# A change to a kernel

A Trainium2 kernel in raw Bass. Each change is traced through the code before it is run; then its result is given, and at the end why.

## The inputs

The reference program's inputs, by name, type and shape:

~~~text
L0_attn_x: float32 [4, 1024, 256]
L0_attn_wq: float32 [256, 256]
L0_attn_bq: float32 [256]
L0_attn_wk: float32 [256, 256]
L0_attn_bk: float32 [256]
L0_attn_wv: float32 [256, 256]
L0_attn_bv: float32 [256]
L0_attn_wo: float32 [256, 256]
L0_attn_bo: float32 [256]
L0_ffn_sg_w: float32 [512, 256]
L0_ffn_su_w: float32 [512, 256]
L0_ffn_sd_w: float32 [256, 512]
L0_ffn_router_w: float32 [8, 256]
L0_ffn_routing_bias: float32 [8]
L0_ffn_wg: float32 [8, 512, 256]
L0_ffn_wu: float32 [8, 512, 256]
L0_ffn_wd: float32 [8, 256, 512]
L1_attn_Wq: float32 [256, 256]
L1_attn_bq: float32 [256]
L1_attn_Wk: float32 [256, 64]
L1_attn_bk: float32 [64]
L1_attn_Wv: float32 [256, 64]
L1_attn_bv: float32 [64]
L1_attn_Wo: float32 [256, 256]
L1_attn_bo: float32 [256]
L1_ffn_gate_w: float32 [8, 256]
L1_ffn_W1: float32 [8, 384, 256]
L1_ffn_W2: float32 [8, 256, 192]
L1_ffn_Ws1: float32 [768, 256]
L1_ffn_Ws2: float32 [256, 384]
~~~

## The kernel

This version passes the check below. Parts that the changes do not touch are left out, as marked.

~~~python
import concourse.bass as bass
from concourse import mybir
from contextlib import ExitStack, contextmanager
F32 = mybir.dt.float32
F32R = mybir.dt.float32r
BF16 = mybir.dt.bfloat16
I32 = mybir.dt.int32
ALU = mybir.AluOpType
ACT = mybir.ActivationFunctionType
AX = mybir.AxisListType
P = 128
B, N, D = 4, 1024, 256
T = B * N // P
TB = N // P
KD = D // P
# ... lines 16 to 18 left out
NKV, GROUPS = 4, 4
def ge(eng, sem, value):
    if not (isinstance(value, int) and value <= 0):
        eng.wait_ge(sem, value)
def tiles(eng, n, unroll, step):
    for u in range(unroll):
        step(u, u)
    if n > unroll:
        with eng.Fori(1, n // unroll) as k:
            for u in range(unroll):
                step(k * unroll + u, u)
class Core:
    def __init__(self, nc, ctx):
# ... lines 32 to 34 left out
        self.mean_var = ctx.enter_context(nc.sbuf_tensor("mean_var", [P, T, 2], F32))
        self.rstd = ctx.enter_context(nc.sbuf_tensor("rstd", [P, T], F32))
        self.minus_half = ctx.enter_context(nc.sbuf_tensor("minus_half", [P, T], F32))
        self.ident = ctx.enter_context(nc.sbuf_tensor("ident", [P, P], F32))
        Phase.psum = ctx.enter_context(nc.psum_tensor("psum", [P, 8 * 512], F32))
class Phase:
    def __init__(self, nc, name):
        self.nc, self.name, self.ctx, self.next_bank = nc, name, ExitStack(), 0
# ... lines 43 to 46 left out
    def sb(self, name, shape, dt=F32):
        return self.ctx.enter_context(self.nc.sbuf_tensor(f"{self.name}_{name}", shape, dt))
    def ps(self, banks=1):
        first, self.next_bank = self.next_bank, self.next_bank + banks
        return self.psum[:, first * 512:(first + banks) * 512]
    def sem(self, name):
        sem = self.nc.alloc_semaphore(f"{self.name}_{name}")
        self.taken_semaphores.append(sem)
        return sem
# ... lines 56 to 62 left out
    def block(self):
        return self.nc.Block()
def constants(core):
    nc = core.nc
    with Phase(nc, "const") as ph:
        zeroed = ph.sem("zeroed")
        with ph.block() as block:
            @block.gpsimd
            def _(pool):
                nc.gpsimd.memset(core.minus_half[:, :], -0.5)
                nc.gpsimd.memset(core.ident[:, :], 0.0).then_inc(zeroed, 1)
                pool.wait_ge(zeroed, 1)
                nc.gpsimd.affine_select(out=core.ident[:, :], in_=core.ident[:, :], compare_op=ALU.not_equal,
                                        fill=1.0, base=0, pattern=[[-1, P]], channel_multiplier=1).then_inc(zeroed, 1)
                pool.wait_ge(zeroed, 2)
def split_weights(core, name, parts):
    nc = core.nc
    with Phase(nc, name) as ph:
# ... lines 81 to 86 left out
        with ph.block() as block:
            @block.sync
            def _(sp):
                for i, (src, _, _) in enumerate(parts):
                    ge(sp, low_done, i - 1)
                    sp.dma_start(staged(i), src).then_inc(loaded[i % 2], 16)
            @block.scalar
            def _(act):
                for i, (_, high, _) in enumerate(parts):
                    act.wait_ge(loaded[i % 2], 16 * (i // 2 + 1))
                    nc.scalar.activation(high, staged(i), ACT.Copy).then_inc(high_done, 1)
            @block.vector
            def _(dve):
                for i, (_, high, low) in enumerate(parts):
                    dve.wait_ge(high_done, i + 1)
                    nc.vector.tensor_tensor(low, staged(i), high.bitcast(F32), ALU.subtract).then_inc(low_done, 1)
class Stats:
    def __init__(self, ph, name):
# ... lines 105 to 111 left out
    def aggregate(self, dve, at, n, times, mean, factor):
# ... lines 113 to 119 left out
        nc.vector.tensor_scalar(mean, mean, factor, None, ALU.mult).then_inc(self.mean_done, 1)
        nc.vector.scalar_tensor_tensor(out=spread, in0=spread, scalar=0.25, in1=spread, op0=ALU.mult,
                                       op1=ALU.mult).then_inc(self.summed, 1)
# ... lines 123 to 125 left out
    def rstd(self, pool, out, at, n, times, minus_half, eps_added, done):
# ... lines 127 to 129 left out
        nc.gpsimd.tensor_scalar(var, var, EPS, 1.0, ALU.add, ALU.mult).then_inc(eps_added, 1)
# ... lines 131 to 140 left out
            def _(sp):
                for b in range(B):
                    sp.dma_start(core.x[:, b * TB:(b + 1) * TB, :], x_dram[b, :, :, :]).then_inc(x_in[b], 16)
            @block.vector
            def _(dve):
                for b in range(B):
                    dve.wait_ge(x_in[b], 16)
                    for i in range(b * TB, (b + 1) * TB):
                        nc.vector.bn_stats(stats.halves[:, i, :], core.x[:, i, :]).then_inc(x_stats, 1)
                dve.wait_ge(x_stats, T)
                stats.aggregate(dve, 0, T, 0, core.mean_var[:, :, 0], 0.5)
            @block.gpsimd
            def _(pool):
                stats.rstd(pool, core.rstd[:, :], 0, T, 0, core.minus_half[:, :], eps_added, rstd_done)
def residual(core, name, gather=None, project=None, out_dram=None, follow=None):
    nc = core.nc
    G = 4
    NG = T // G
    LAG = 3
    with Phase(nc, name) as ph:
# ... lines 161 to 165 left out
        if gather is not None:
            r, y_rows = gather
            rows = y_rows.rearrange("j p d -> (j p) d")
            got = ph.sb("got", [P, 2, G, 2, D])
            came = [[ph.sem(f"came{j}{t}") for t in range(G)] for j in range(2)]
# ... lines 171 to 184 stand in the diff
        if out_dram is not None:
            stored = ph.sem("stored")
        follower = follow(ph) if follow is not None else None
        STEPS = NG + 2 if follower is None else NG + LAG + 1
        WHOLE = 2
        before_of = {}
        def steps(eng, step):
            if follower is not None:
# ... lines 193 to 203 left out
        with ph.block() as block:
            @block.sync
            def _(sp):
                if project is not None:
                    sp.dma_start(bias[:, :], bias_row).then_inc(bias_in, 16)
# ... lines 209 to 217 left out
            def _(pool):
# ... lines 219 to 222 left out
                for g in range(NG + 2 if follower is None else NG + 3):
                    if gather is not None and g < NG:
                        ge(pool, added, (g - 1) * G)
                        for t in range(G):
                            for c in range(2):
                                pool.indirect_dma_start(
                                    got[:, g % 2, t, c, :], None, rows,
                                    bass.IndirectOffsetOnAxis(ap=r.slots[:, g * G + t, c:c + 1], axis=0))\
                                    .then_inc(came[g % 2][t], 16)
                    if follower is not None and g >= 3:
                        x_stats_of.rstd(pool, core.rstd[:, (g - 3) * G:(g - 2) * G], (g - 3) * G, G, g - 3,
                                        core.minus_half[:, 0:G], x_eps, rstd_x_done)
                    if 2 <= g < NG + 2:
                        y_stats_of.rstd(pool, rstd_y[:, (g - 2) * G:(g - 1) * G], (g - 2) * G, G, g - 2,
                                        core.minus_half[:, 0:G], y_eps, rstd_y_done)
                if out_dram is None and follower is None:
# ... lines 239 to 260 stand in the diff
                    for k in range(KD):
                        for at, wt in ((at_high, wo_high), (at_low, wo_high), (at_high, wo_low)):
# ... lines 263 to 273 stand in the diff
                    act.wait_ge(bias_in, 16)
                    nc.scalar.activation(bias_parts[0][:, :], bias[:, :], ACT.Copy).then_inc(bias_high, 1)
                    act.wait_ge(ones_set, 1)
                    nc.scalar.activation(ones_r[:, :], ones[:, :], ACT.Copy).then_inc(ones_kept, 1)
                def keep(i, j):
                    act.wait_ge(projected, i + 1)
                    nc.scalar.activation(core.y[:, i, :], out_ps[j][:, 0:D], ACT.Copy).then_inc(kept, 1)
                def step(g, j):
                    peeled = isinstance(g, int)
                    following = follower is not None and not (peeled and not LAG <= g < NG + LAG)
                    for t in range(G):
# ... lines 285 to 299 stand in the diff
                            nc.scalar.activation(core.y[:, i, :], core.y[:, i, :], ACT.Identity,
                                                 bias=neg_mean[:, bass.ds(i, 1)]).then_inc(centred, 1)
                        if following:
                            follower.scalar_tile(act, g - LAG, (j - LAG) % 2, t)
                    if following:
                        follower.scalar_rest(act, g - LAG)
                steps(act, step)
            @block.vector
            def _(dve):
                if project is not None:
                    dve.wait_ge(bias_high, 1)
                    nc.vector.tensor_tensor(bias_parts[1][:, :], bias[:, :], bias_parts[0][:, :].bitcast(F32),
                                            ALU.subtract).then_inc(bias_low, 1)
                def add_gathered(g, j, before):
                    for c, done in ((0, first_added), (1, added)):
                        for t in range(G):
                            i = g * G + t
                            if c == 0:
                                dve.wait_ge(came[j][t], before * 32 + 32)
                            else:
                                dve.wait_ge(first_added, i + 1)
                            nc.vector.scalar_tensor_tensor(out=core.y[:, i, :], in0=got[:, j, t, c, :],
                                                           scalar=r.weights[:, i, c:c + 1], in1=core.y[:, i, :],
# ... lines 323 to 329 stand in the diff
                    if gather is not None:
                        dve.wait_ge(added, i + 1)
                    if project is not None:
                        dve.wait_ge(kept, i + 1)
                    nc.vector.bn_stats(y_stats_of.halves[:, i, :], core.y[:, i, :]).then_inc(y_stats, 1)
                def add(i):
                    dve.wait_ge(centred, i + 1)
                    nc.vector.scalar_tensor_tensor(out=core.x[:, i, :], in0=core.y[:, i, :],
                                                   scalar=rstd_y[:, bass.ds(i, 1)], in1=core.x[:, i, :],
                                                   op0=ALU.mult, op1=ALU.add).then_inc(x_ready, 1)
                def x_halves(i):
                    if out_dram is None:
                        dve.wait_ge(x_ready, i + 1)
                        nc.vector.bn_stats(x_stats_of.halves[:, i, :], core.x[:, i, :]).then_inc(x_stats, 1)
                def step(g, j):
                    peeled = isinstance(g, int)
                    before = before_of["k"] if not peeled else g // 2
                    following = follower is not None and not (peeled and not LAG <= g < NG + LAG)
                    forming, counting, adding = (not (peeled and g >= NG), not (peeled and not 1 <= g <= NG),
# ... lines 349 to 362 stand in the diff
                            if t == 0:
                                dve.wait_ge(rstd_y_done, g - 1)
                            add((g - 2) * G + t)
                            if t >= 1:
# ... lines 367 to 372 stand in the diff
                    if adding:
                        x_halves((g - 2) * G + G - 1)
                        if follower is not None:
                            dve.wait_ge(x_stats, (g - 1) * G)
# ... lines 377 to 382 stand in the diff
def linear_attention(core, qkv_high, qkv_low, bias_q_col, bias_kv_row, zero_dram):
    nc = core.nc
    G = 4
    GROUPS_B = TB // G
    with Phase(nc, "la") as ph:
        xhat = [ph.sb(f"xhat{j}", [P, D]) for j in range(2)]
        xt_high = [ph.sb(f"xt_high{h}", [P, KD, G * P], F32R) for h in range(GROUPS_B)]
        xt_low = [ph.sb(f"xt_low{h}", [P, KD, G * P], F32R) for h in range(GROUPS_B)]
# ... lines 391 to 404 left out
        turn_ps = [ph.ps() for j in range(2)]
# ... lines 406 to 411 left out
        s = {n: ph.sem(n) for n in ("bias_in", "ones_set", "zeroed", "zeros_out", "masks", "xhat_done", "turned",
# ... lines 413 to 419 left out
        def slots(eng, slot):
            def turn(b):
                for w in range(TB):
                    slot(b, w)
# ... lines 424 to 428 left out
        with ph.block() as block:
# ... lines 430 to 457 left out
            def _(dve):
# ... lines 459 to 461 left out
                def norm(i, j):
                    ge(dve, s["turned"], i - 1)
                    nc.vector.tensor_scalar(xhat[j][:, :], core.x[:, i, :], core.mean_var[:, i, 0:1],
                                            core.rstd[:, bass.ds(i, 1)], ALU.subtract, ALU.mult)\
                        .then_inc(s["xhat_done"], 1)
# ... lines 467 to 473 left out
                def add_bias(i, j):
                    dve.wait_ge(s["projected"], i + 1)
# ... lines 476 to 579 left out
            def _(pe):
                def turn(i, j):
                    pe.wait_ge(s["xhat_done"], i + 1)
# ... lines 583 to 586 left out
                    last.then_inc(s["turned"], 1)
                def project_kv(i, w):
# ... lines 589 to 597 left out
                    last.then_inc(s["projected"], 1)
# ... lines 599 to 643 left out
class AttentionProjections:
    G = 4
    NG = T // G
    def __init__(self, core, ph, w_high, w_low, bias_col, q_dram, k_dram, v_all):
        self.core, self.nc = core, core.nc
        self.w_high, self.w_low, self.bias_col = w_high, w_low, bias_col
        self.q_dram, self.k_dram, self.v_all = q_dram, k_dram, v_all
        G = self.G
        self.xhat = [ph.sb(f"xhat{j}", [P, D]) for j in range(2)]
        self.xt_high = [ph.sb(f"xt_high{j}", [P, KD, G * P], F32R) for j in range(2)]
        self.xt_low = [ph.sb(f"xt_low{j}", [P, KD, G * P], F32R) for j in range(2)]
        self.lin = [ph.sb(f"lin{m}", [P, G * P]) for m in range(3)]
        self.high = [ph.sb(f"high{m}", [P, G * P], F32R) for m in range(3)]
        self.low = [ph.sb(f"low{m}", [P, G * P], F32R) for m in range(3)]
        self.bias = ph.sb("bias", [P, 3])
        self.turn_ps = [ph.ps() for j in range(2)]
        self.proj_ps = [ph.ps() for m in range(3)]
        self.v_ps = ph.ps()
        self.s = {n: ph.sem(n) for n in ("bias_in", "v_cleared", "xhat_done", "turned", "xt_high", "xt_low",
                                         "projected", "linear", "part_high", "part_low", "stored", "v_turned",
                                         "v_kept")}
    def turned_tile(self, u):
# ... lines 666 to 671 stand in the diff
            sp.wait_ge(s["part_low"], g * 3 + 3)
            cols = bass.ds(g * (G * P), G * P)
            for part, source in ((0, self.high), (1, self.low)):
                for m in range(2):
# ... lines 676 to 678 left out
        tiles(sp, self.NG, 2, lambda g, u: store(g))
        sp.wait_ge(s["stored"], 96 * self.NG)
    def gpsimd_begin(self, pool):
        s, v_all = self.s, self.v_all
        self.nc.gpsimd.memset(v_all[:, :, :, :], 0.0).then_inc(s["v_cleared"], 1)
        pool.wait_ge(s["v_cleared"], 1)
        self.nc.gpsimd.memset(v_all[:, :, :, DH:DH + 1], 1.0).then_inc(s["v_cleared"], 1)
    def vector_norm(self, dve, i, j):
        core, s = self.core, self.s
        ge(dve, s["turned"], i - 1)
        self.nc.vector.tensor_scalar(self.xhat[j][:, :], core.x[:, i, :], core.mean_var[:, i, 0:1],
                                     core.rstd[:, bass.ds(i, 1)], ALU.subtract, ALU.mult).then_inc(s["xhat_done"], 1)
    def vector_tile(self, dve, g, j, u):
# ... lines 692 to 697 left out
        dve.wait_ge(s["xt_high"], i + 1)
        part = slice(u * P, (u + 1) * P)
        self.nc.vector.tensor_tensor(self.xt_low[j][:, :, part], self.turned_tile(u),
                                     self.xt_high[j][:, :, part].bitcast(F32), ALU.subtract).then_inc(s["xt_low"], 1)
    def vector_rest(self, dve, g):
        s, G, nc = self.s, self.G, self.nc
# ... lines 704 to 706 left out
        for m in range(3):
            dve.wait_ge(s["part_high"], g * 3 + (m + 1))
            nc.vector.tensor_tensor(self.low[m][:, :], self.lin[m][:, :], self.high[m][:, :].bitcast(F32),
                                    ALU.subtract).then_inc(s["part_low"], 1)
# ... lines 711 to 714 left out
    def scalar_tile(self, act, g, j, u):
        s, i = self.s, g * self.G + u
        if u == 0:
            ge(act, s["projected"], g * 3 - 3)
        act.wait_ge(s["turned"], i + 1)
        self.nc.scalar.activation(self.xt_high[j][:, :, u * P:(u + 1) * P], self.turned_tile(u), ACT.Copy)\
            .then_inc(s["xt_high"], 1)
    def scalar_rest(self, act, g):
# ... lines 723 to 728 left out
        for m in range(3):
            act.wait_ge(s["projected"], g * 3 + (m + 1))
# ... lines 731 to 733 left out
            nc.scalar.activation(self.high[m][:, :], self.lin[m][:, :], ACT.Copy).then_inc(s["part_high"], 1)
    def tensor_all(self, pe):
        core, nc, s, G = self.core, self.nc, self.s, self.G
        def group(g, j):
            for u in range(G):
                i = g * G + u
                pe.wait_ge(s["xhat_done"], i + 1)
# ... lines 741 to 744 left out
                last.then_inc(s["turned"], 1)
            pe.wait_ge(s["xt_low"], g * G + G)
            for m in range(3):
# ... lines 748 to 755 left out
                last.then_inc(s["projected"], 1)
# ... lines 757 to 763 left out
def softmax_attention(core, q_dram, k_dram, v_all, negmax_dram, o_dram):
# ... lines 765 to 769 left out
    STEPS = NKV * KT
    MAXES = HEADS * QT
    KV_MAXES = GROUPS * QT
    AHEAD = 4
    HALF = HEADS // 2
    with Phase(nc, "sa") as ph:
# ... lines 776 to 798 left out
        def maxima_beside(step):
            at = (step + AHEAD) % (STEPS // 2)
# ... lines 801 to 806 left out
        with ph.block() as block:
# ... lines 808 to 1008 left out
            def _(dve):
# ... lines 1010 to 1013 left out
                def maxima_parts(b, h, half):
                    before = b * 4 + (h * 2 + half)
# ... lines 1016 to 1059 left out
def attention_normalised(core, o_dram):
    nc = core.nc
    U = 2 * B
    with Phase(nc, "an") as ph:
        o_in = [ph.sb(f"o_in{j}", [P, 512]) for j in range(NKV)]
        recip = [ph.sb(f"recip{j}", [P, 4, GROUPS]) for j in range(NKV)]
        turn_ps = [ph.ps() for j in range(NKV)]
        loaded = [ph.sem(f"loaded{j}") for j in range(NKV)]
        s = {n: ph.sem(n) for n in ("turned", "recip_done", "done")}
        with ph.block() as block:
            @block.sync
            def _(sp):
                def unit(u, _):
                    for kv in range(NKV):
                        ge(sp, s["turned"], u * NKV + (kv - NKV + 1))
                        sp.dma_start(o_in[kv][:, :], o_dram[u, kv, :, :]).then_inc(loaded[kv], 16)
                tiles(sp, U, 1, unit)
# ... lines 1077 to 1088 left out
            def _(dve):
                def unit(u, _):
                    for kv in range(NKV):
                        dve.wait_ge(s["turned"], u * NKV + (kv + 1))
                        ps = turn_ps[kv][:, :].rearrange("p (q g c) -> p q g c", q=4, g=GROUPS)
# ... lines 1094 to 1102 left out
F16 = mybir.dt.float16
E = 8
SLOT_TILES = 2 * T + E
W_SCALE = 64.0
# ... lines 1107 to 1119 left out
            def _(sp):
                for i, (src, _, _) in enumerate(parts):
                    ge(sp, low_done, i - 1)
                    sp.dma_start(staged(i), src).then_inc(loaded[i % 2], 16)
            @block.scalar
            def _(act):
                for i, (_, high, _) in enumerate(parts):
                    act.wait_ge(loaded[i % 2], 16 * (i // 2 + 1))
                    nc.scalar.activation(high, staged(i), ACT.Copy, scale=W_SCALE).then_inc(high_done, 1)
            @block.vector
            def _(dve):
                for i, (_, high, low) in enumerate(parts):
                    dve.wait_ge(high_done, i + 1)
                    nc.vector.scalar_tensor_tensor(out=low, in0=staged(i), scalar=W_SCALE, in1=high,
                                                   op0=ALU.mult, op1=ALU.subtract).then_inc(low_done, 1)
class Weights:
    def __init__(self, ph, n, F):
        self.n, self.F, self.KF = n, F, -(-F // P)
        self.up = [ph.sb(f"up_{x}", [P, n, KD, 2 * F], F16) for x in ("high", "low")]
        self.down = [ph.sb(f"down_{x}", [P, n, self.KF, D], F16) for x in ("high", "low")]
# ... lines 1140 to 1154 left out
    def part(self, half, e, u):
        if u < 2:
            return self.up[half][:, bass.ds(e, 1), u, :].rearrange("p e f -> p (e f)")
        at = slice(0, self.KF // 2) if u == 2 else slice(self.KF // 2, self.KF)
        return self.down[half][0:self.part_shape(u)[0], bass.ds(e, 1), at, :].rearrange("p e k d -> p (e k d)")
    def parts(self, up_dram, down_dram):
        F = self.F
# ... lines 1162 to 1173 left out
def shared_expert(core, name, w, x_rows, slots_of, w_next, next_dram):
    nc = core.nc
    F, KF = w.F, w.KF
# ... lines 1177 to 1181 left out
    with Phase(nc, name) as ph:
        x_in = [ph.sb(f"x_in{j}", [P, D]) for j in range(2)]
        xt = [[ph.sb(f"xt_{x}{j}", [P, KD, P], F16) for x in ("high", "low")] for j in range(2)]
        gate = [ph.sb(f"gate{j}", [P, KF * P]) for j in range(2)]
        hidden = [ph.sb(f"hidden{j}", [P, KF * P]) for j in range(2)]
        ht = [[ph.sb(f"ht_{x}{j}", [P, KF * P], F16) for x in ("high", "low")] for j in range(2)]
# ... lines 1188 to 1202 left out
        def slots(eng, slot):
            def turn(k):
                for u in range(UNROLL):
                    slot(k, u)
# ... lines 1207 to 1214 left out
        with ph.block() as block:
            @block.sync
            def _(sp):
                for e in range(E):
                    for u in range(UNROLL):
                        ge(sp, next_low, e * UNROLL + u - 1)
                        source = w_next.part_source(*next_dram, e, u)
                        sp.dma_start(staged_part(u).rearrange("p (k f) -> p k f", k=source.shape[1]), source)\
                            .then_inc(staged[u % 2], 16)
# ... lines 1224 to 1235 left out
                def high(i, j):
                    act.wait_ge(s["x_turned"], i + 1)
                    ge(act, s["lined"], i - 1)
                    nc.scalar.activation(xt[j][0][:, :, :], xt_ps[j][:, 0:D].rearrange("p (k t) -> p k t", k=KD),
                                         ACT.Copy).then_inc(s["xt_high"], 1)
# ... lines 1241 to 1266 left out
            def _(dve):
                def norm(i, j, before):
                    ge(dve, s["x_turned"], i - 1)
                    ge(dve, sent[j], before * 32)
                    nc.vector.tensor_scalar(x_in[j][:, :], core.x[:, i, :], core.mean_var[:, i, 0:1],
                                            core.rstd[:, bass.ds(i, 1)], ALU.subtract, ALU.mult)\
                        .then_inc(s["x_ready"], 1)
                def low(i, j):
                    dve.wait_ge(s["xt_high"], i + 1)
                    ge(dve, s["lined"], i - 1)
                    nc.vector.tensor_tensor(xt[j][1][:, :, :], xt_ps[j][:, 0:D].rearrange("p (k t) -> p k t", k=KD),
                                            xt[j][0][:, :, :], ALU.subtract).then_inc(s["xt_low"], 1)
                def multiply(i, j):
# ... lines 1280 to 1322 left out
            def _(pe):
                def turn(i, j):
# ... lines 1325 to 1337 left out
                def up(out, j, column):
                    for f in range(KF):
                        at = column + f * P
# ... lines 1341 to 1363 left out
def routed_experts(core, name, w, x_rows, y_rows, expert_of):
    nc = core.nc
    F, KF = w.F, w.KF
    n = SLOT_TILES
    with Phase(nc, name) as ph:
        x_in = [ph.sb(f"x_in{j}", [P, D]) for j in range(2)]
        xt = [[ph.sb(f"xt_{x}{j}", [P, KD, P], F16) for x in ("high", "low")] for j in range(2)]
        gate = [ph.sb(f"gate{j}", [P, F]) for j in range(2)]
        hidden = [ph.sb(f"hidden{j}", [P, F]) for j in range(2)]
        ht = [[ph.sb(f"ht_{x}{j}", [P, KF, P], F16) for x in ("high", "low")] for j in range(2)]
# ... lines 1374 to 1394 left out
        with ph.block() as block:
            @block.sync
            def _(sp):
                def load(i, j):
                    ge(sp, s["x_turned"], i - 1)
                    sp.dma_start(x_in[j][:, :], x_rows[i, :, :]).then_inc(x_loaded[j], 16)
                tiles(sp, n, 2, load)
# ... lines 1402 to 1410 left out
            def _(act):
                def high(i, j):
                    act.wait_ge(s["x_turned"], i + 1)
                    ge(act, s["lined"], i - 1)
                    nc.scalar.activation(xt[j][0][:, :, :], blocks(xt_ps[:, 0:D]), ACT.Copy).then_inc(s["xt_high"], 1)
# ... lines 1416 to 1427 left out
                def pair(k):
# ... lines 1429 to 1439 left out
            def _(dve):
                def low(i, j):
                    dve.wait_ge(s["xt_high"], i + 1)
                    ge(dve, s["lined"], i - 1)
                    nc.vector.tensor_tensor(xt[j][1][:, :, :], blocks(xt_ps[:, 0:D]), xt[j][0][:, :, :],
                                            ALU.subtract).then_inc(s["xt_low"], 1)
                def multiply(i, j):
# ... lines 1447 to 1464 left out
                def pair(k):
                    for j in range(2):
                        i = k * 2 + j
                        peeled = isinstance(i, int)
# ... lines 1469 to 1481 left out
            def _(pe):
                def turn(i, j, before):
# ... lines 1484 to 1522 left out
                def pair(k):
                    e = experts(k)
                    for j in range(2):
                        i = k * 2 + j
                        peeled = isinstance(i, int)
# ... lines 1528 to 1540 left out
class Routing:
    def __init__(self, ph):
        self.logits = ph.sb("logits", [P, T, E])
        self.slots = ph.sb("slots", [P, T, 2], I32)
        self.weights = ph.sb("weights", [P, T, 2])
        self.expert_of = ph.sb("expert_of", [P, SLOT_TILES // 2, 4], I32)
def route(core, name, r, normalise, bias_row):
    nc = core.nc
    with Phase(nc, name) as ph:
# ... lines 1550 to 1557 left out
        before = ph.sb("before", [P, P])
# ... lines 1559 to 1577 left out
        with ph.block() as block:
            @block.sync
            def _(sp):
                if bias_row is not None:
                    sp.dma_start(bias[:, :], bias_row.to_broadcast([P, E])).then_inc(bias_in, 16)
            @block.gpsimd
            def _(pool):
                nc.gpsimd.memset(ones[:, :], 1.0).then_inc(masks, 1)
                nc.gpsimd.memset(before[:, :], 1.0).then_inc(masks, 1)
# ... lines 1587 to 1594 left out
            def _(pe):
                pe.wait_ge(masks, 5)
                pe.wait_ge(both_done, 1)
                flat = both[:, :, :].rearrange("p t e -> p (t e)")
                nc.tensor.matmul(rank_ps[:, 0:T * E], before[:, :], flat, start=True, stop=True)
                nc.tensor.matmul(total_ps[:, 0:T * E], ones[:, :], flat, start=True, stop=True).then_inc(counted, 1)
            @block.scalar
            def _(act):
                act.wait_ge(exp_ready, 1)
                nc.scalar.activation(expd[:, :, :], shifted[:, :, :], ACT.Exp).then_inc(exp_done, 1)
            @block.vector
            def _(dve):
# ... lines 1607 to 1630 left out
                if normalise:
                    nc.vector.tensor_scalar(shifted[:, :, :], top[:, :, :], -1.0, None, ALU.mult).then_inc(exp_ready, 1)
# ... lines 1633 to 1639 left out
                else:
                    nc.vector.tensor_tensor(shifted[:, :, :], top[:, :, :], top[:, :, 0:1].to_broadcast([P, T, E]),
                                            ALU.subtract).then_inc(exp_ready, 1)
# ... lines 1643 to 1662 left out
                then(nc.vector.tensor_scalar(starts[:, :], starts[:, :], float(P), None, ALU.mult))
                then(nc.vector.tensor_tensor(slot[:, :, :], slot[:, :, :],
                                             starts[:, :].unsqueeze(1).to_broadcast([P, T, E]), ALU.add))
                for c in range(2):
                    then(nc.vector.tensor_tensor(picked[:, :, :], chosen[c][:, :, :], slot[:, :, :], ALU.mult))
# ... lines 1668 to 1670 left out
                                             tile_iota[:, :].unsqueeze(2).to_broadcast([P, SLOT_TILES, E]), ALU.is_le))
                then(nc.vector.tensor_reduce(expert_f[:, :], passed[:, :, :], AX.X, ALU.add))
                pairs = expert_f[:, :].rearrange("p (k c) -> p k c", c=2)
                nc.vector.tensor_scalar(r.expert_of[:, :, 1:3], pairs, float(E - 1), None, ALU.min)
# ... lines 1675 to 1766 stand in the diff
            w = Weights(pw, E, F)
            with Phase(nc, name + "s") as ps:
                w_shared = Weights(ps, 1, shared_F)
                with Phase(nc, name + "l") as pl:
                    router = [pl.sb(f"router_{x}", [P, KD, E], F16) for x in ("high", "low")]
# ... lines 1772 to 1784 stand in the diff
        core = Core(nc, ctx)
        constants(core)
        x_dram = a["L0_attn_x"].rearrange("b (u p) d -> b p u d", p=P)
        out_dram = out.rearrange("b (u p) d -> b p u d", p=P)
        x_rows = nc.dram_tensor("x_rows", (SLOT_TILES, P, D), F32, kind="Internal").ap()
        y_rows = nc.dram_tensor("y_rows", (SLOT_TILES, P, D), F32, kind="Internal").ap()
        x_statistics(core, x_dram)
# ... lines 1792 to 1812 stand in the diff
                low = pw.sb("low", [P, KD, 3 * P], F32R)
                split_weights(core, "w2s", [(a["qkv1"][k * P:(k + 1) * P, :], high[:, k, :], low[:, k, :])
                                            for k in range(KD)])
                residual(core, "m0g", gather=(r, y_rows), follow=lambda phase: AttentionProjections(
                    core, phase, high, low, a["bias_qkv1"], q_dram, k_dram, v_all))
# ... lines 1818 to 1834 stand in the diff
    from concourse.bass_utils import run_bass_kernel_spmd as _run
    given = {k: _np.asarray(v) for k, v in inputs.items()}
    laid = {
# ... lines 1838 to 1841 left out
        "L0_attn_wo": given["L0_attn_wo"],
        "bias_o0": given["L0_attn_bo"][None, :],
# ... lines 1844 to 1853 left out
        "down0": given["L0_ffn_wd"].transpose(0, 2, 1),
# ... lines 1855 to 1858 left out
        "down1": given["L1_ffn_W2"].transpose(0, 2, 1),
    }
    nc = _bacc.Bacc("TRN2", target_bir_lowering=False, num_devices=1)
    arrays, args = {}, {}
    for name, v in laid.items():
        v = _np.ascontiguousarray(v)
# ... lines 1865 to 1869 stand in the diff
~~~

## The check

Each version is built for the chip and then run in the instruction-level simulator with its race detector on. The run must end, and the outputs must be finite and agree with the reference within bounds. A version can fail by a data race, a semaphore race, a deadlock, NaN or inf, wrong values, a read of memory that it has not written, or a refusal by the build. The simulator fills memory that was never written with NaN and refuses most reads of bytes that still belong to an earlier tile.

## Change 1, to the kernel above

~~~diff
--- before.py
+++ after.py
@@ -171,14 +171,15 @@
             first_added, added = ph.sem("first_added"), ph.sem("added")
         if project is not None:
             wo_high, wo_low, bias_row = project
-            at_high = [ph.sb(f"at_high{j}", [P, KD, P], F32R) for j in range(G)]
-            at_low = [ph.sb(f"at_low{j}", [P, KD, P], F32R) for j in range(G)]
+            TURNED, OUT = (G, G) if follow is None else (3, 2)
+            at_high = [ph.sb(f"at_high{j}", [P, KD, P], F32R) for j in range(TURNED)]
+            at_low = [ph.sb(f"at_low{j}", [P, KD, P], F32R) for j in range(TURNED)]
             bias = ph.sb("bias", [1, D])
             bias_parts = [ph.sb(f"bias_{x}", [1, D], F32R) for x in ("high", "low")]
             ones = ph.sb("ones", [1, P])
             ones_r = ph.sb("ones_r", [1, P], F32R)
-            turn_ps = [ph.ps() for j in range(G)]
-            out_ps = [ph.ps() for j in range(G)]
+            turn_ps = [ph.ps() for j in range(TURNED)]
+            out_ps = [ph.ps() for j in range(OUT)]
             bias_in, ones_set, bias_high, bias_low, ones_kept = (
                 ph.sem(n) for n in ("bias_in", "ones_set", "bias_high", "bias_low", "ones_kept"))
             turned, high, low, projected, kept = (ph.sem(n) for n in ("turned", "high", "low", "projected", "kept"))
@@ -239,22 +240,22 @@
                     x_stats_of.rstd(pool, core.rstd[:, :], 0, T, 0, core.minus_half[:, :], x_eps, rstd_x_done)
             @block.tensor
             def _(pe):
-                if follower is not None:
-                    follower.tensor_all(pe)
                 if project is None:
+                    if follower is not None:
+                        follower.tensor_all(pe)
                     return
                 pe.wait_ge(bias_low, 1)
                 pe.wait_ge(ones_kept, 1)
                 def turn(i, j):
-                    ge(pe, low, i - G + 1)
+                    ge(pe, low, i - TURNED + 1)
                     for k in range(KD):
                         last = nc.tensor.transpose(turn_ps[j][:, k * P:(k + 1) * P],
                                                    core.y[:, i, k * P:(k + 1) * P], core.ident[:, :])
                     last.then_inc(turned, 1)
                 def project_tile(i, j):
                     pe.wait_ge(low, i + 1)
-                    ge(pe, kept, i - G + 1)
-                    out = out_ps[j][:, 0:D]
+                    ge(pe, kept, i - OUT + 1)
+                    out = out_ps[i % OUT][:, 0:D]
                     for part in range(2):
                         nc.tensor.matmul(out, ones_r[:, :], bias_parts[part][:, :], start=(part == 0), stop=False)
                     n = 0
@@ -263,11 +264,15 @@
                             n += 1
                             last = nc.tensor.matmul(out, at[j][:, k, :], wt[:, k, :], start=False, stop=(n == 3 * KD))
                     last.then_inc(projected, 1)
-                for i in range(T + 2):
+                for i in range(T + 2 if follower is None else T + LAG * G):
                     if i < T:
-                        turn(i, i % G)
-                    if i >= 2:
-                        project_tile(i - 2, (i - 2) % G)
+                        turn(i, i % TURNED)
+                    if 2 <= i < T + 2:
+                        project_tile(i - 2, (i - 2) % TURNED)
+                    if follower is not None and i >= LAG * G:
+                        follower.tensor_tile(pe, i - LAG * G)
+                if follower is not None:
+                    follower.tensor_end(pe)
             @block.scalar
             def _(act):
                 if project is not None:
@@ -285,15 +290,15 @@
                         if project is not None and not (peeled and g >= NG):
                             i = g * G + t
                             act.wait_ge(turned, i + 1)
-                            ge(act, projected, i - G + 1)
-                            nc.scalar.activation(at_high[t][:, :, :],
-                                                 turn_ps[t][:, 0:D].rearrange("p (k t) -> p k t", k=KD),
+                            at = i % TURNED if isinstance(i, int) else t
+                            ge(act, projected, i - TURNED + 1)
+                            nc.scalar.activation(at_high[at][:, :, :],
+                                                 turn_ps[at][:, 0:D].rearrange("p (k t) -> p k t", k=KD),
                                                  ACT.Copy).then_inc(high, 1)
                             if not (peeled and i < 2):
-                                keep(i - 2, (t - 2) % G)
-                            if peeled and i == T - 1:
-                                keep(i - 1, t - 1)
-                                keep(i, t)
+                                keep(i - 2, (t - 2) % OUT)
+                        if project is not None and peeled and g == NG and t < 2:
+                            keep(T - 2 + t, (T - 2 + t) % OUT)
                         if not (peeled and not 2 <= g < NG + 2):
                             act.wait_ge(y_stats_of.mean_done, g - 1)
                             i = (g - 2) * G + t
@@ -323,7 +328,7 @@
                                                            op0=ALU.mult, op1=ALU.add).then_inc(done, 1)
                 def lower(i, j):
                     dve.wait_ge(high, i + 1)
-                    ge(dve, projected, i - G + 1)
+                    ge(dve, projected, i - TURNED + 1)
                     nc.vector.tensor_tensor(at_low[j][:, :, :], turn_ps[j][:, 0:D].rearrange("p (k t) -> p k t", k=KD),
                                             at_high[j][:, :, :].bitcast(F32), ALU.subtract).then_inc(low, 1)
                 def y_halves(i):
@@ -349,14 +354,12 @@
                                                  not (peeled and not 2 <= g < NG + 2))
                     if forming and gather is not None:
                         add_gathered(g, j, before)
-                    if follower is not None and not (peeled and g < LAG + 1):
-                        follower.vector_rest(dve, g - LAG - 1)
                     if following:
                         dve.wait_ge(rstd_x_done, g - LAG + 1)
                         dve.wait_ge(x_stats_of.mean_done, g - LAG + 1)
                     for t in range(G):
                         if forming and project is not None:
-                            lower(g * G + t, t)
+                            lower(g * G + t, (g * G + t) % TURNED if peeled else t)
                         if counting:
                             y_halves((g - 1) * G + t)
                         if adding:
@@ -367,6 +370,8 @@
                                 x_halves((g - 2) * G + t - 1)
                         if following:
                             follower.vector_tile(dve, g - LAG, (j - LAG) % 2, t)
+                        if t == 2 and follower is not None and not (peeled and g < LAG + 1):
+                            follower.vector_rest(dve, g - LAG - 1)
                     if counting:
                         dve.wait_ge(y_stats, g * G)
                         y_stats_of.aggregate(dve, (g - 1) * G, G, g - 1, neg_mean[:, bass.ds((g - 1) * G, G)], -0.5)
@@ -377,6 +382,8 @@
                             x_stats_of.aggregate(dve, (g - 2) * G, G, g - 2,
                                                  core.mean_var[:, bass.ds((g - 2) * G, G), 0], 0.5)
                 steps(dve, step)
+                if follower is not None:
+                    follower.vector_end(dve)
                 if out_dram is None and follower is None:
                     dve.wait_ge(x_stats, T)
                     x_stats_of.aggregate(dve, 0, T, 0, core.mean_var[:, :, 0], 0.5)
@@ -666,6 +673,8 @@
         return self.turn_ps[u % 2][:, 0:D].rearrange("p (k t) -> p k t", k=KD)
     def sync_begin(self, sp):
         sp.dma_start(self.bias[:, :], self.bias_col).then_inc(self.s["bias_in"], 16)
+    def vector_end(self, dve):
+        pass
     def sync_all(self, sp):
         s, G, q_dram, k_dram = self.s, self.G, self.q_dram, self.k_dram
         def store(g):
@@ -1675,92 +1684,75 @@
                 nc.vector.tensor_scalar(r.expert_of[:, 1:, 0], pairs[:, 0:SLOT_TILES // 2 - 1, 1], float(E - 1), None,
                                         ALU.min)
                 then(nc.vector.tensor_scalar(r.expert_of[:, 0:1, 0], pairs[:, 0:1, 1], float(E - 1), None, ALU.min))
-def router_logits(core, name, router, logits):
-    nc = core.nc
-    G = 2
-    NG = T // G
-    with Phase(nc, name) as ph:
-        xhat = [ph.sb(f"xhat{j}", [P, G, D]) for j in range(2)]
-        xt = [[ph.sb(f"xt_{x}{j}", [P, G * KD, P], F16) for x in ("high", "low")] for j in range(2)]
-        turn_ps = [ph.ps() for j in range(2)]
-        logit_ps = ph.ps()
-        s = {n: ph.sem(n) for n in ("xhat_done", "turned", "high", "low", "logged", "kept")}
-        with ph.block() as block:
-            @block.tensor
-            def _(pe):
-                def turn(g, j):
-                    pe.wait_ge(s["xhat_done"], g * G + G)
-                    ge(pe, s["low"], g - 1)
-                    for u in range(G):
-                        for k in range(KD):
-                            at = u * KD + k
-                            last = nc.tensor.transpose(turn_ps[j][:, at * P:(at + 1) * P],
-                                                       xhat[j][:, u, k * P:(k + 1) * P], core.ident[:, :])
-                    last.then_inc(s["turned"], 1)
-                def multiply(g, j):
-                    pe.wait_ge(s["low"], g + 1)
-                    for u in range(G):
-                        n = 0
-                        for k in range(KD):
-                            for a in range(2):
-                                for b in range(2):
-                                    n += 1
-                                    last = nc.tensor.matmul(logit_ps[:, bass.ds(g * (G * E) + u * E, E)],
-                                                            xt[j][a][:, u * KD + k, :], router[b][:, k, :],
-                                                            start=(n == 1), stop=(n == 4 * KD))
-                    last.then_inc(s["logged"], 1)
-                def pair(k, more=True):
-                    turn(k * 2 + 1, 1)
-                    multiply(k * 2, 0)
-                    if more:
-                        turn(k * 2 + 2, 0)
-                    multiply(k * 2 + 1, 1)
-                turn(0, 0)
-                pair(0)
-                with pe.Fori(1, NG // 2 - 1) as k:
-                    pair(k)
-                pair(NG // 2 - 1, more=False)
-            @block.scalar
-            def _(act):
-                def high(g, j):
-                    act.wait_ge(s["turned"], g + 1)
-                    ge(act, s["logged"], g - 1)
-                    nc.scalar.activation(xt[j][0][:, :, :], turn_ps[j][:, :].rearrange("p (k t) -> p k t", t=P),
-                                         ACT.Copy).then_inc(s["high"], 1)
-                tiles(act, NG, 2, high)
-            @block.vector
-            def _(dve):
-                def norm(g, j):
-                    ge(dve, s["turned"], g - 1)
-                    for u in range(G):
-                        nc.vector.tensor_scalar(xhat[j][:, u, :], core.x[:, g * G + u, :],
-                                                core.mean_var[:, g * G + u, 0:1],
-                                                core.rstd[:, bass.ds(g * G + u, 1)], ALU.subtract, ALU.mult)\
-                            .then_inc(s["xhat_done"], 1)
-                def low(g, j):
-                    dve.wait_ge(s["high"], g + 1)
-                    ge(dve, s["logged"], g - 1)
-                    nc.vector.tensor_tensor(xt[j][1][:, :, :], turn_ps[j][:, :].rearrange("p (k t) -> p k t", t=P),
-                                            xt[j][0][:, :, :], ALU.subtract).then_inc(s["low"], 1)
-                norm(0, 0)
-                norm(1, 1)
-                low(0, 0)
-                norm(2, 0)
-                low(1, 1)
-                with dve.Fori(1, NG // 2 - 1) as k:
-                    norm(k * 2 + 1, 1)
-                    low(k * 2, 0)
-                    norm(k * 2 + 2, 0)
-                    low(k * 2 + 1, 1)
-                norm(NG - 1, 1)
-                low(NG - 2, 0)
-                low(NG - 1, 1)
-                dve.wait_ge(s["logged"], NG)
-                nc.vector.tensor_scalar(logits[:, :, :], logit_ps[:, 0:T * E].rearrange("p (t e) -> p t e", e=E),
-                                        1.0 / W_SCALE, None, ALU.mult).then_inc(s["kept"], 1)
-                dve.wait_ge(s["kept"], 1)
+class RouterLogits:
+    def __init__(self, core, ph, router, logits):
+        self.core, self.nc, self.router, self.logits = core, core.nc, router, logits
+        self.xhat = [ph.sb(f"xhat{j}", [P, D]) for j in range(2)]
+        self.xt = [[ph.sb(f"xt_{x}{j}", [P, KD, P], F16) for x in ("high", "low")] for j in range(2)]
+        self.turn_ps = [ph.ps() for j in range(2)]
+        self.logit_ps = ph.ps()
+        self.s = {n: ph.sem(f"router_{n}") for n in ("xhat_done", "turned", "xt_high", "xt_low", "logged", "kept")}
+    def turned_tile(self, j):
+        return self.turn_ps[j][:, 0:D].rearrange("p (k t) -> p k t", k=KD)
+    def sync_begin(self, sp):
+        pass
+    def sync_all(self, sp):
+        pass
+    def gpsimd_begin(self, pool):
+        pass
+    def vector_norm(self, dve, i, j):
+        core, s = self.core, self.s
+        ge(dve, s["turned"], i - 1)
+        self.nc.vector.tensor_scalar(self.xhat[j][:, :], core.x[:, i, :], core.mean_var[:, i, 0:1],
+                                     core.rstd[:, bass.ds(i, 1)], ALU.subtract, ALU.mult).then_inc(s["xhat_done"], 1)
+    def vector_tile(self, dve, g, j, u):
+        s, i, j = self.s, g * 4 + u, u % 2
+        if u == 0:
+            self.vector_norm(dve, i, 0)
+        if u + 1 < 4:
+            self.vector_norm(dve, i + 1, 1 - j)
+        dve.wait_ge(s["xt_high"], i + 1)
+        ge(dve, s["logged"], i - 1)
+        self.nc.vector.tensor_tensor(self.xt[j][1][:, :, :], self.turned_tile(j), self.xt[j][0][:, :, :],
+                                     ALU.subtract).then_inc(s["xt_low"], 1)
+    def vector_rest(self, dve, g):
+        pass
+    def vector_end(self, dve):
+        dve.wait_ge(self.s["logged"], T)
+        self.nc.vector.tensor_scalar(self.logits[:, :, :], self.logit_ps[:, 0:T * E].rearrange("p (t e) -> p t e", e=E),
+                                     1.0 / W_SCALE, None, ALU.mult).then_inc(self.s["kept"], 1)
+        dve.wait_ge(self.s["kept"], 1)
+    def scalar_tile(self, act, g, j, u):
+        s, i, j = self.s, g * 4 + u, u % 2
+        act.wait_ge(s["turned"], i + 1)
+        ge(act, s["logged"], i - 1)
+        self.nc.scalar.activation(self.xt[j][0][:, :, :], self.turned_tile(j), ACT.Copy).then_inc(s["xt_high"], 1)
+    def scalar_rest(self, act, g):
+        pass
+    def tensor_tile(self, pe, i):
+        s, j = self.s, i % 2
+        pe.wait_ge(s["xhat_done"], i + 1)
+        ge(pe, s["xt_low"], i - 1)
+        for k in range(KD):
+            last = self.nc.tensor.transpose(self.turn_ps[j][:, k * P:(k + 1) * P], self.xhat[j][:, k * P:(k + 1) * P],
+                                            self.core.ident[:, :])
+        last.then_inc(s["turned"], 1)
+        if i >= 1:
+            self.tensor_logits(pe, i - 1)
+    def tensor_logits(self, pe, i):
+        s, j, n = self.s, i % 2, 0
+        pe.wait_ge(s["xt_low"], i + 1)
+        for k in range(KD):
+            for a in range(2):
+                for b in range(2):
+                    n += 1
+                    last = self.nc.tensor.matmul(self.logit_ps[:, i * E:(i + 1) * E], self.xt[j][a][:, k, :],
+                                                 self.router[b][:, k, :], start=(n == 1), stop=(n == 4 * KD))
+        last.then_inc(s["logged"], 1)
+    def tensor_end(self, pe):
+        self.tensor_logits(pe, T - 1)
 @contextmanager
-def mixture(core, nc, name, F, shared_F, normalise, router_dram, bias_row, up_s, down_s, up_r, down_r, x_rows, y_rows):
+def mixture(core, nc, name, F, shared_F, normalise, router_dram, bias_row, up_s, down_s, up_r, down_r, x_rows, y_rows, before):
     with Phase(nc, name) as ph:
         r = Routing(ph)
         with Phase(nc, name + "w") as pw:
@@ -1772,13 +1764,13 @@
                     split_scaled(core, name + "ws", w_shared.parts(up_s, down_s) +
                                  [(router_dram.rearrange("(k p) e -> p k e", p=P), router[0][:, :, :],
                                    router[1][:, :, :])])
-                    router_logits(core, name + "rl", router, r.logits)
+                    before(lambda phase: RouterLogits(core, phase, router, r.logits))
                     route(core, name + "r", r, normalise, bias_row)
                 shared_expert(core, name + "fs", w_shared, x_rows, r.slots, w, (up_r, down_r))
             routed_experts(core, name + "fx", w, x_rows, y_rows, r.expert_of)
         Phase.clear_semaphores(nc)
         yield r
-def build(nc, a, out):
+def build(nc, a, out, upto=99):
     ctx = ExitStack()
     with ctx:
         Phase.taken_semaphores = []
@@ -1792,21 +1784,26 @@
         with Phase(nc, "w0") as ph:
             qkv_high = ph.sb("qkv_high", [P, KD, 3 * D], F32R)
             qkv_low = ph.sb("qkv_low", [P, KD, 3 * D], F32R)
-            wo_high = ph.sb("wo_high", [P, KD, D], F32R)
-            wo_low = ph.sb("wo_low", [P, KD, D], F32R)
             parts = []
             for k in range(KD):
                 parts.append((a["qkv0"][k * P:(k + 1) * P, :], qkv_high[:, k, :], qkv_low[:, k, :]))
-                parts.append((a["L0_attn_wo"][k * P:(k + 1) * P, :], wo_high[:, k, :], wo_low[:, k, :]))
             split_weights(core, "w0s", parts)
             linear_attention(core, qkv_high, qkv_low, a["bias_q0"], a["bias_kv0"], x_rows)
-            residual(core, "wo0", project=(wo_high, wo_low, a["bias_o0"]))
+        def projection(name, wo_dram, bias_row):
+            def before(follow):
+                with Phase(nc, name) as pw:
+                    high = pw.sb("high", [P, KD, D], F32R)
+                    low = pw.sb("low", [P, KD, D], F32R)
+                    split_weights(core, name + "s", [(wo_dram[k * P:(k + 1) * P, :], high[:, k, :], low[:, k, :])
+                                                     for k in range(KD)])
+                    residual(core, name + "r", project=(high, low, bias_row), follow=follow)
+            return before
         q_dram = nc.dram_tensor("q_scratch", (2, D, B * N), F32, kind="Internal").ap()
         k_dram = nc.dram_tensor("k_scratch", (2, NKV * DH, B * N), F32, kind="Internal").ap()
         o_dram = nc.dram_tensor("o_scratch", (2 * B, NKV, P, N // 2), F32, kind="Internal").ap()
         negmax_dram = nc.dram_tensor("negmax_scratch", (2 * B, 2, HEADS, N // 2), F32, kind="Internal").ap()
         with mixture(core, nc, "m0", 512, 512, True, a["router0"], a["bias_r0"], a["up0s"], a["down0s"], a["up0"],
-                     a["down0"], x_rows, y_rows) as r, Phase(nc, "v") as ph:
+                     a["down0"], x_rows, y_rows, projection("wo0", a["L0_attn_wo"], a["bias_o0"])) as r, Phase(nc, "v") as ph:
             v_all = ph.sb("v_all", [P, T, NKV, 32])
             with Phase(nc, "w2") as pw:
                 high = pw.sb("high", [P, KD, 3 * P], F32R)
@@ -1818,17 +1815,11 @@
             softmax_attention(core, q_dram, k_dram, v_all, negmax_dram,
                               o_dram.rearrange("(b h) k p t -> b h k p t", h=2))
         attention_normalised(core, o_dram)
-        with Phase(nc, "w3") as pw:
-            high = pw.sb("high", [P, KD, D], F32R)
-            low = pw.sb("low", [P, KD, D], F32R)
-            split_weights(core, "w3s", [(a["wo1"][k * P:(k + 1) * P, :], high[:, k, :], low[:, k, :])
-                                        for k in range(KD)])
-            residual(core, "wo1", project=(high, low, a["bias_o1"]))
         Phase.clear_semaphores(nc)
         with mixture(core, nc, "m1", 192, 384, False, a["router1"], None, a["up1s"], a["down1s"], a["up1"],
-                     a["down1"], x_rows, y_rows) as r:
+                     a["down1"], x_rows, y_rows, projection("wo1", a["wo1"], a["bias_o1"])) as r:
             residual(core, "m1g", gather=(r, y_rows), out_dram=out_dram)
-def kernel(**inputs):
+def kernel(upto=4, **inputs):
     import numpy as _np
     import concourse.bacc as _bacc
     from concourse import mybir as _mybir
@@ -1865,5 +1856,5 @@
         arrays[f"in_{name}"] = v
         args[name] = nc.dram_tensor(f"in_{name}", v.shape, _mybir.dt.from_np(v.dtype), kind="ExternalInput").ap()
     out = nc.dram_tensor("out_x", (B, N, D), _mybir.dt.float32, kind="ExternalOutput").ap()
-    build(nc, args, out)
+    build(nc, args, out, upto)
     return _run(nc, [arrays], core_ids=[0]).results[0]["out_x"]
~~~

### Trace

1. The diff, hunk by hunk.
- `residual` buffers: `TURNED, OUT = (G, G)` without a follower, `(3, 2)` with one. `at_high`, `at_low` and `turn_ps` take TURNED entries, `out_ps` takes OUT.
- PE: `follower.tensor_all` is called only without `project`. `turn` and `project_tile` get new distances, and the loop interleaves `tensor_tile`, with `tensor_end` after the loop.
- ACT: index `at`, wait `i - TURNED + 1`, and the last two `keep` calls move to `g == NG`.
- DVE: `lower` changes distance and index; `vector_rest` moves behind t == 2; `vector_end` is added.
- `AttentionProjections` gains an empty `vector_end`.
- `router_logits` becomes `RouterLogits`, with 2 `xhat`, 4 F16 `xt`, 3 banks and 6 semaphores.
- `mixture` takes `before`. `build` forms `projection` and drops the two old projection residuals. `upto` is added and no printed line uses it.

2. PSUM. The passing kernel had 4 `turn_ps` + 4 `out_ps` = 8 banks, so residual allocates no other. Now 3 + 2 plus the follower's 2 + 1 gives 8 × 2 KiB, exactly the size of `Phase.psum`. `logit_ps` needs 32 × 8 = 256 fp32 of the 512 in its bank. Fits.

3. SBUF at the new nesting in m0, F = 512. Core x and y are 32 KiB each, small core tensors about 1, Routing about 2. `Weights(pw, 8, 512)`: up 2 × 32 KiB, down 2 × 16, so 96. Shared weights take 12, and wo high and low 4.
Residual's printed parts are 6 (at), 3 (bias), 1 (ones), with statistics around 3. The follower is 2 + 2. The total is about 196 KiB, against the roughly 208 usable that the Trainium skill's SBUF page states. No overflow shows, and the two wo matrices no longer sit beside linear attention.

4. Can index t = 3 reach a list of three? `at = i % TURNED if isinstance(i, int) else t` and `... if peeled else t` would fail only if `g` were a loop register with a follower present. The body of `steps` under `if follower is not None:` is left out. What is printed fits Python integers there: Pool's loop and PE's new loop are both plain `range`. A loop-register `g` would also send register indices to follower tiles. This stays the main unseen point. Without a follower TURNED is 4 and t is in range.

5. Slot reuse in the projection. `turn(i)` waits `low >= i-2`, so tile i-3, the last user of bank i % 3, has been subtracted; `lower` itself waits for `high`, so ACT's read is covered too. For i = 3 the wait is low >= 1; for i = 31 it is 29.
`project_tile(m)` waits `kept >= m-1`, so tile m-2 has left `out_ps[m % 2]`. ACT and DVE wait `projected >= i-2` before rewriting `at_high/at_low[i % 3]`, last read by tile i-3.
`keep(i - 2, (t - 2) % OUT)` uses bank t % 2, and tile 4g+t-2 has that parity. At g = 8, t = 0 and 1 keep tiles 30 and 31 from banks 0 and 1. All 32 are kept once, in order.

6. Could PE's interleaving close a cycle? PE iteration i does turn(i), project(i-2), tile(i-12).
Middle trip g = 5, t = 1, i = 21. Before turn(21), PE must finish tile(8), needing `xhat_done >= 9`, and logits(7), needing `xt_low >= 8`. DVE supplies xhat 8 in `vector_tile` at (5,0), before its own `lower(21)`; xt_low 8 came from step 4.
For t = 2, turn(22) needs tile(9), whose xhat is also made at (5,0) by `vector_norm(dve, i + 1, 1 - j)`, and logits(8), whose `xt_low` ends DVE (5,0). That subtract waits `xt_high >= 9`: ACT's `scalar_tile` at (5,0), which waits for PE's tile(8) at i = 20. PE's project(18) there waits low >= 19, already met. No cycle.

7. First follower trip, g = 3. DVE waits `rstd_x_done >= 1` and `mean_done >= 1`; x group 0 was aggregated at the end of DVE step 2, and Pool's g = 3 turn does its rstd first. Then `lower(12)` needs turned 13, and PE turns 12 before tile(0). DVE's `add(4)` needs `centred`, which ACT increments before `scalar_tile`, so ACT's wait on router `turned` does not hold it back. Closed.

8. Last trips. At g = 8, ACT's `keep(31)` needs projected 32, made at PE i = 33 after tile(20). That tile needs xhat 20, from DVE (8,0). DVE there needs `kept >= 29`, met in step 7. DVE's y_halves(31) is at (8,3), after keep(31) at ACT (8,1). PE ends at i = 43 with tile(31), then `tensor_end` does logits(31). DVE's `vector_end` waits logged >= 32 after step 11, whose `vector_rest` is empty. Ends.

9. Follower races. xhat[j] is rewritten for tile n after `turned >= n-1`, that is after tile n-2 was transposed. Router `turn_ps[j]` is rewritten after `xt_low >= i-1`, meaning tile i-2; ACT reads that bank first and DVE waits `xt_high`, so two engines never meet in it.
`xt[j]` is rewritten after `logged >= i-1` on both ACT and DVE, so tile i-2 is multiplied. `logit_ps` is touched by PE alone until `logged` is 32. The PSUM page says a start clears written bits of the bank, not data, and each tile's group ends before the next starts, so earlier logits survive.

10. Are `core.x`, `mean_var` and `rstd` ready for the norms? x group g-3 was finished in DVE step g-1 and its `x_halves` waited `x_ready`. Pool's rstd and the mean are waited for at the top of each following step. Pool writes other groups' columns afterwards. Yes.

11. Moving `vector_rest` for AttentionProjections. It needs `part_high` of the previous group, made by ACT's `scalar_rest` at the end of the prior step. ACT's next `scalar_rest` follows all four of its tiles, so `part_low` is still early enough. `vector_tile` at t = 0..2 needs xt_high, which follows `turned`; those are printed as depending on xhat and the projections. PE's V part is left out, but its place ahead of the next group's xhat was already required when `vector_rest` preceded `vector_tile`. No printed wait closes a cycle.

12. Order of data. `before(...)` runs after `split_scaled` writes `router` and before `route` reads `r.logits`; `vector_end` waits `kept`. `core.y` still holds the attention output, because nothing between writes it. wo is split within `projection`. `RouterLogits` defines every follower method printed as called when `project` is given. F16 scale and the 1/W_SCALE are unchanged, as is the operand legality of the copies and transposes. Names differ: `wo0r_router_turned` against `wo0r_turned`.

13. Forecast. The riskiest new access is PE's in-order mix of turns and router tiles against DVE's `lower`, closed by LAG * G = 12. The residual doubt is the left-out body of `steps`, then unseen parts of the V path. Nothing printed fails, so a pass is expected.

Verdict before the run: it passes the check (chance of passing: 83 in 100).

### Result

The version passed the check.

## Why change 1 passed

A near version deadlocked:

~~~text
DeadlockException: Deadlock detected!
simulate(): machine quiescent with 19 timeline(s) still parked — deadlock:
  core 0 I-2092: parked on SemWait { wait: SyncWait { sync_type: semaphore, id: 152, ant_name: Some("wo0r_x_var_done"), wait_mode: sem_ge_imm, wait_value: Some(6), wait_reg: None }, receive_overhead_ns: 35 }
  core 0 I-2766: parked on SemWait { wait: SyncWait { sync_type: semaphore, id: 171, ant_name: Some("wo0r_router_xhat_done"), wait_mode: sem_ge_imm, wait_value: Some(21), wait_reg: None }, receive_overhead_ns: 12 }
[cut]
~~~

From that version to this one:

~~~diff
--- before.py
+++ after.py
@@ -298,7 +298,6 @@
                             if not (peeled and i < 2):
                                 keep(i - 2, (t - 2) % OUT)
-                            if peeled and i == T - 1:
-                                keep(i - 1, (t - 1) % OUT)
-                                keep(i, t % OUT)
+                        if project is not None and peeled and g == NG and t < 2:
+                            keep(T - 2 + t, (T - 2 + t) % OUT)
                         if not (peeled and not 2 <= g < NG + 2):
                             act.wait_ge(y_stats_of.mean_done, g - 1)
~~~

The place that could most easily break is where ACT drains the last two projected tiles. `keep(31)` waits `projected` 32. PE issues `project_tile(31)` at i = 33, behind router `tensor_tile(20)` at i = 32, which waits `xhat_done` 21. DVE forms that xhat at step 8, t = 0, after waiting `rstd_x_done` 6 at the top of the step. Group 5 of x must therefore be complete first, and `add(23)` in DVE step 7 waits for `centred` 24.

In the near version ACT ran `keep(i, t % OUT)` at i = 31, before it centred tile 23 in that same turn. This closes a cycle: ACT waits on PE, PE on DVE's xhat, and DVE on ACT's centring. The message shows PE's side, `wo0r_router_xhat_done` at 21, and `wo0r_x_var_done` at 6. The second is likely Pool's wait for group 5, since the lines of `rstd` are left out. The ACT and DVE waits are cut from the message.

The line that keeps this version right is `if project is not None and peeled and g == NG and t < 2:`. It puts `keep(31)` at step 8, t = 1, after tile 23 is centred. `keep(30)` at t = 0 needs only `projected` 31, which PE makes at i = 32 before tile 20. The deciding rule, that each engine's in-order waits must close no cycle, comes from the code and the message.

On a chip. No chip run of this version is shown, and a pass in the simulator leaves that open.

The trace in hindsight. The forecast was right. Step 8 decided it: `keep(31)` behind tile 20 at i = 33, and that tile's xhat from DVE step 8, recount correctly. It stopped short of what lets DVE enter step 8: `centred` 24 from ACT step 7, the link that the near version cut. Step 7 checked the centring order only for the trip g = 3, and step 13 ranked `lower` against the router tiles as riskiest. Steps 4 and 11 rested on the left-out body of `steps` and the left-out V part, and step 3 guessed the statistics' size. The passing run settles those doubts for the simulator.

To carry over. When another stage's tiles are interleaved into an in-order PE loop, trace each drain wait in the final turns through the PE work now ahead of it. Check that the waiting engine does not still owe a later instruction that this work depends on.
